# A change to a kernel

A Trainium2 kernel in raw Bass. Each change is traced through the code before it is run; then its result is given, and at the end why.

## The inputs

From the reference program:

~~~python
kernel_name = 'mk_prb_d1_jaxref_r8_1b20d5'
~~~

The reference program's inputs, by name, type and shape:

~~~text
L0_attn_hidden_states: float32 [1, 1024, 512]
L0_attn_q_weight: float32 [512, 512]
L0_attn_q_scale: float32 [512]
L0_attn_k_weight: float32 [128, 512]
L0_attn_k_scale: float32 [128]
L0_attn_v_weight: float32 [128, 512]
L0_attn_v_scale: float32 [128]
L0_attn_o_weight: float32 [512, 512]
L0_attn_o_scale: float32 [512]
L0_ffn_gate_t: int32 [1792, 512]
L0_ffn_up_t: int32 [1792, 512]
L0_ffn_down_t: int32 [512, 1792]
L0_ffn_gate_s: float32 [1792]
L0_ffn_up_s: float32 [1792]
L0_ffn_down_s: float32 [512]
~~~

## The kernel

This version passes the check below. Parts that the changes do not touch are left out, as marked.

~~~python
from contextlib import ExitStack
import concourse.bass as bass
from concourse import mybir
F32 = mybir.dt.float32
F16 = mybir.dt.float16
BF16 = mybir.dt.bfloat16
U8 = mybir.dt.uint8
ALU = mybir.AluOpType
ACT = mybir.ActivationFunctionType
AX = mybir.AxisListType
RMAX = bass.bass_isa.ReduceOp.max
P = 128
D = 16
EPS = 1e-5
SMALL = 1e-8
HUGE = 1e6
VTOP = 16384.0
TINY = 1e-30
def layer_kernel(nc, x, wq, wk, wv, wo, sq, sk, sv, so, gate, up, down, sg, su, sd, out,
                 q_scratch, k_scratch, o_scratch, r_scratch):
    T, H = x.shape
    HC = H // P
    TT = T // P
    HALF = T // 2
    NH, NKV = wq.shape[1] // D, wk.shape[1] // D
    KV = NKV * D
    REP = NH // NKV
    FT = gate.shape[0]
    QT = NH * D // P
    HPT = P // D
    TERMS = 6
    KROWS = TERMS * D
    SROWS = KROWS + 3
    UNITS = REP * HALF // P
    NQKV = (NH + 2 * NKV) * D
    SCALE = float(D) ** -0.5
    NG = NKV
    NP = NG // 2
    STEPS = 2 * TT
    FU = 2 * FT
# ... lines 41 to 58 stand in the diff
    D_OUT = [20, 24, 28]
    FILL = 4
    FILLS = [(i, f, part) for i in range(FILL) for f in range(FT) for part in range(2)]
    DBANK = [0, 1, 2, 3, 4, 5, 7, 6]
    tail = [("O", 0), ("D", 4), ("O", 1), ("D", 5), ("O", 2), ("D", 6), ("O", 3), ("D", 7)] + [("O", i) for i in range(4, 8)]
    def at(gp, s):
        gp = gp + s // (2 * STEPS)
        s = s % (2 * STEPS)
        return gp, s // STEPS, s % STEPS // TT, s % TT
    with ExitStack() as ctx:
        def sb(name, shape, dt):
            return ctx.enter_context(nc.sbuf_tensor(name, shape, dt))
        def sem(name):
            return ctx.enter_context(nc.semaphore(name))
        ps = ctx.enter_context(nc.psum_tensor("ps", [P, 8, 512], F32))
        def bank_pair(r):
            return ps[:, 2 * r:2 * r + 2, :].rearrange("p b n -> p (b n)")
# ... lines 76 to 81 stand in the diff
        rstd = sb("rstd", [P, TT], F32)
        room1 = sb("room1", [P, HC * (NQKV + H)], F32)
        wt = room1[:, 0:HC * NQKV].rearrange("p (c n) -> p c n", c=HC)
        wot = room1[:, HC * NQKV:].rearrange("p (c n) -> p c n", c=HC)
        room2 = sb("room2", [P, 2 * REP * HALF], F32)
        xp = room2[:, :].bitcast(F16).rearrange("p (a c n) -> p a c n", a=2, c=HC)
        xhi, xlo = xp[:, 0], xp[:, 1]
# ... lines 89 to 95 stand in the diff
        hb = room3[:, 4 * HALF:6 * HALF].rearrange("p (b n) -> p b n", b=2)
        oparts = room1[:, 0:QT * T].bitcast(F16).rearrange("p (t a n) -> p t a n", t=QT, a=2)
        sgn = sb("sgn", [P, HC, NQKV], F16)
        sgno = sb("sgno", [P, HC, H], F16)
        scqk = sb("scqk", [P, QT + 1], F32)
        cqk = sb("cqk", [P, QT + 1], F32)
        svb = sb("svb", [P, KV], F32)
        sob = sb("sob", [P, H], F32)
        dsb = sb("dsb", [P, H], F32)
        gsc = sb("gsc", [P, FT], F32)
        usc = sb("usc", [P, FT], F32)
        vg = sb("vg", [P, 4], F32)
        gain = sb("gain", [P, 4], F32)
        wf = sb("wf", [P, 2, 2, HC * P], F16)
        wd = sb("wd", [P, FT, H], F16)
        ffn = [room3[:, i * H:(i + 1) * H] for i in range(6)]
# ... lines 112 to 117 stand in the diff
        gb = sb("gb", [P, T], U8)
        parts = sb("parts", [P, 3, T], BF16)
        res = parts[:, :, :].rearrange("p a n -> p (a n)").bitcast(F32).rearrange("p (b n) -> p b n", b=3)
        qst = sb("qst", [P, 2, 2, REP, HALF], BF16)
        kA = sb("kA", [P, 2, T], BF16)
# ... lines 123 to 134 stand in the diff
        consts_ready = sem("consts_ready")
        kones_ready = sem("kones_ready")
        eps_ready = sem("eps_ready")
        pool_step = sem("pool_step")
        ln_step = sem("ln_step")
        stats_ready = sem("stats_ready")
        std_ready = sem("std_ready")
        xn_ready = sem("xn_ready")
        xT_ready = sem("xT_ready")
        xhi_ready = sem("xhi_ready")
        xlo_ready = sem("xlo_ready")
        sign_ready = sem("sign_ready")
        mag_ready = sem("mag_ready")
        sums_ready = sem("sums_ready")
        factor_step = sem("factor_step")
        factors_ready = sem("factors_ready")
# ... lines 151 to 154 left out
        guard_step = sem("guard_step")
# ... lines 156 to 162 left out
        vext_ready = sem("vext_ready")
# ... lines 164 to 167 left out
        up_ready = sem("up_ready")
        th_ready = sem("th_ready")
        gt_ready = sem("gt_ready")
        h_ready = sem("h_ready")
        hhi_ready = sem("hhi_ready")
        hlo_ready = sem("hlo_ready")
# ... lines 174 to 207 left out
        def normalize_io(eng, u):
            t, c0, n = NORM[u]
            for hf in range((c0 + n) // HALF):
                eng.wait_ge(osb_free[hf], 16 * (2 * t + 3))
            heads = o_scratch.rearrange("(h z d) n -> h z d n", z=2, d=D)[t * HPT:(t + 1) * HPT]
            eng.dma_start(rsum[:, u, 0:n // D],
                          heads[:, 1, 0, c0:c0 + n].rearrange("h (b n) -> h b n", b=D)).then_inc(sums_loaded[u], 16)
            if t >= 2:
                eng.wait_ge(o_split, t - 1)
            eng.dma_start(y[:, t % 2, c0:c0 + n], heads[:, 0, :, c0:c0 + n]).then_inc(num_loaded[u], 16)
            eng.wait_ge(rsum_ready, u + 1)
            rec = r_scratch[t * HPT:(t + 1) * HPT, c0:c0 + n]
            eng.dma_start(rec.rearrange("h (b n) -> h b n", b=D), rsum[:, u, 0:n // D]).then_inc(rsum_stored[u], 16)
# ... lines 221 to 223 left out
            eng.dma_start(ga[:, c0:c0 + n], rec.unsqueeze(1).to_broadcast([HPT, D, n])).then_inc(rec_loaded[u], 16)
        x_v = x.rearrange("(i p) h -> i p h", p=P)
        block = ctx.enter_context(nc.Block())
        @block.sync
        def _(sp):
            def load_queries(g, par, hf):
                src = q_scratch[bass.ds(g * REP, REP), :, :, hf * HALF:(hf + 1) * HALF]
                row = 0
                for n in (3, 2, 1):
                    sp.dma_start(qst[row:row + n * D, par, hf],
                                 src[:, 3 - n:3].rearrange("h t d n -> (t d) h n")).then_inc(q_loaded[par][hf], 16)
                    row += n * D
            def load_keys(buf, loaded, g, par):
                sp.dma_start(buf[0:KROWS, par, :],
                             k_scratch[bass.ds(g, 1)].rearrange("g t d n -> (g t d) n")).then_inc(loaded[par], 16)
            def load_shift(v, par, hf):
                sp.wait_ge(shift_ready, v + 1)
# ... lines 241 to 246 stand in the diff
            sp.sem_inc(probs_free, 2)
            sp.sem_inc(pv_free, 1)
# ... lines 249 to 257 stand in the diff
                    continue
                splits += 1
                sp.wait_ge(mid_ready, splits)
                sp.wait_ge(split_done, splits)
                if what == K_:
                    for term, part in enumerate([0, 1, 2, 0, 1, 0]):
                        sp.dma_start(k_scratch[:, term], parts[:, part, :]).then_inc(k_stored, 16)
                    sp.wait_ge(k_stored, 16 * TERMS)
# ... lines 266 to 268 left out
                else:
                    for part in range(3):
                        sp.dma_start(q_scratch[what * HPT:(what + 1) * HPT, 2 - part], parts[:, part, :]).then_inc(q_stored, 16)
                    if what == 0:
                        sp.wait_ge(q_stored, 48)
# ... lines 274 to 276 left out
            sp.wait_ge(q_stored, 48 * QT)
            load_shift(0, 0, 0)
            def half_ended(gp, s, last):
                _, par, hf, _ = at(gp, s - 1)
                v = gp * 4 + s // TT - 1
                g = gp * 2 + par
                if not last:
                    sp.wait_ge(scores_ready, (v + 1) * REP * TT)
                    load_queries(g + 2, par, hf)
                    if hf == 0:
                        sp.wait_ge(rows_ready, (g + 1) * 2 * UNITS)
# ... lines 288 to 292 left out
                sp.wait_ge(pv_free, v + 2)
                sp.dma_start(o_scratch[bass.ds(g * (REP * 2 * D), REP * 2 * D), hf * HALF:(hf + 1) * HALF],
                             osb[:, hf, :]).then_inc(osb_free[hf], 16)
            load_shift(1, 0, 1)
            for gp in range(NP - 1):
                for s in range(TT, 2 * STEPS + 1, TT):
                    half_ended(gp, s, False)
            for s in range(TT, 2 * STEPS + 1, TT):
                half_ended(NP - 1, s, True)
                if s >= STEPS + TT:
                    normalize_io(sp, QT - 1 + (s - STEPS - TT) // TT)
            for kind, i in tail:
                if kind == "O":
                    sp.wait_ge(out_ready, i + 1)
                    sp.dma_start(out.rearrange("(i p) h -> i p h", p=P)[i], ffn[i]).then_inc(out_stored, 16)
            sp.wait_ge(out_stored, 16 * TT)
        @block.gpsimd
        def _(pool):
# ... lines 311 to 316 left out
                pool.dma_start(wf[:, f % 2, 1, :], up[f]).then_inc(wf_loaded[f % 2], 16)
            nc.gpsimd.memset(ident[:, :], 0.0).then_inc(pool_step, 1)
            pool.wait_ge(pool_step, 1)
            nc.gpsimd.affine_select(out=ident[:, :], in_=ident[:, :], compare_op=ALU.not_equal, fill=1.0, base=0,
                                    pattern=[[-1, P]], channel_multiplier=1).then_inc(consts_ready, 1)
            nc.gpsimd.memset(ones[:, :], 1.0).then_inc(consts_ready, 1)
            load_ffn(0)
            load_ffn(1)
# ... lines 325 to 330 stand in the diff
                    nc.gpsimd.partition_all_reduce(vg[:, 1:2], vg[:, 0:1], P, RMAX).then_inc(vred_ready, 1)
                if kind != "F":
                    continue
                f, hf = w // 2, w % 2
                if hf == 0 and 1 <= f < FT - 1:
                    pool.wait_ge(up_ready, w)
# ... lines 337 to 345 stand in the diff
            for g in range(2, NG):
                pool.wait_ge(probs_free, 2 + STEPS * (g - 1))
                nc.gpsimd.tensor_copy(vcur[:, g % 2, :, :], vext[:, :, g, :]).then_inc(vcur_ready, 1)
            for u in range(QT - 1):
                normalize_io(pool, u)
            for i in range(TT):
                if i >= 3:
                    pool.wait_ge(res_added, i - 2)
                pool.dma_start(res[:, i % 3, :], x_v[i]).then_inc(res_loaded[i % 3], 16)
                if i >= 2:
                    add_residual(i - 2)
            for i in range(TT - 2, TT):
# ... lines 358 to 366 stand in the diff
            act.dma_start(sob[:, :], so.to_broadcast([P, H])).then_inc(vec_loaded, 16)
# ... lines 368 to 404 stand in the diff
                    act.wait_ge(vscale_ready, 1)
                    act.wait_ge(consts_ready, 3)
# ... lines 407 to 413 stand in the diff
                        act.wait_ge(k_stored, 16 * TERMS)
# ... lines 415 to 431 stand in the diff
                act.wait_ge(probs_free, step + 1)
                for r in range(REP):
                    act.wait_ge(scores_ready, step * REP + r + 1)
                    nc.scalar.activation(probs[:, s % 2, r, :], ps[:, 4 + r % 2, :], ACT.Exp,
                                         scale=SCALE).then_inc(scores_free, 1)
            def take_output(gp, s):
                _, par, hf, _ = at(gp, s - 1)
                v = gp * 4 + s // TT - 1
                act.wait_ge(probs_free, (v + 1) * TT + 2)
                act.wait_ge(osb_free[hf], 16 * (gp * 2 + par + 1))
                nc.scalar.copy(osb[:, hf, :], ps[:, 6, :]).then_inc(pv_free, 1)
            def o_high(u):
# ... lines 444 to 450 stand in the diff
                    if not (gp == NP - 1 and s == 2 * STEPS):
                        exps(gp, s)
                    if s % TT == 0:
                        take_output(gp, s)
                    if gp == NP - 1 and s in O_SPLIT:
                        o_high(O_SPLIT.index(s))
            for u in range(len(O_SPLIT), NU):
                o_high(u)
        @block.vector
        def _(dve):
            nc.vector.memset(eps[:, :], EPS).then_inc(eps_ready, 1)
            nc.vector.memset(kB[KROWS:P, :, :], 1.0).then_inc(kones_ready, 1)
# ... lines 463 to 470 stand in the diff
            def normalize(i):
                nonlocal ln
                dve.wait_ge(std_ready, i + 1)
                nc.vector.reciprocal(rstd[:, i:i + 1], std[:, i:i + 1]).then_inc(ln_step, 1)
                ln += 1
# ... lines 476 to 496 stand in the diff
                steps += 1
# ... lines 498 to 508 stand in the diff
            dve.wait_ge(gmax_ready, 1)
            step(nc.vector.tensor_scalar(gain[:, 2:3], gain[:, 1:2], 8.0, 1e-30, ALU.mult, ALU.max))
# ... lines 511 to 528 stand in the diff
            def row_max(n, hf, idx):
                dve.wait_ge(rows_ready, n + 1)
                nc.vector.tensor_reduce(nmx[:, hf, idx:idx + 1], bank_pair(idx % 2), AX.X, ALU.max,
                                        negate=True).then_inc(rows_free, 1)
            def split_max(v, hf):
                dve.wait_ge(maxT_ready, v + 1)
                nc.vector.tensor_copy(shp[:, hf, 0, :], ps[0:UNITS, 7, 0:P]).then_inc(shift_step, 1)
                dve.wait_ge(shift_step, 2 * v + 1)
                nc.vector.tensor_tensor(shr[:, :], ps[0:UNITS, 7, 0:P], shp[:, hf, 0, :], ALU.subtract).then_inc(maxT_free, 1)
                dve.wait_ge(maxT_free, v + 2)
                nc.vector.tensor_copy(shp[:, hf, 1, :], shr[:, :]).then_inc(shift_step, 1)
                dve.wait_ge(shift_step, 2 * v + 2)
                nc.vector.tensor_tensor(shp[:, hf, 2, :], shr[:, :], shp[:, hf, 1, :], ALU.subtract).then_inc(shift_ready, 1)
            splits = 0
# ... lines 543 to 558 stand in the diff
                    guard(y[:, n % 2, :], T).then_inc(guarded, 1)
                    if PROJ[n] == V_:
# ... lines 561 to 570 stand in the diff
                    f, hf = n // 2, n % 2
                    dve.wait_ge(th_ready, n + 1)
                    nc.vector.scalar_tensor_tensor(out=gt[:, n % 2, :], in0=th[:, n % 2, :], scalar=1.0,
                                                   in1=ps[:, 4 + 2 * (n % 2), :], op0=ALU.add,
                                                   op1=ALU.mult).then_inc(gt_ready, 1)
                    dve.wait_ge(gt_ready, n + 1)
                    dve.wait_ge(up_ready, n + 1)
                    if n >= 2:
                        dve.wait_ge(hlo_ready, n - 1)
                    nc.vector.scalar_tensor_tensor(out=hb[:, n % 2, :], in0=ps[:, 5 + 2 * (n % 2), :],
                                                   scalar=usc[:, f:f + 1], in1=gt[:, n % 2, :],
                                                   op0=ALU.mult, op1=ALU.mult).then_inc(h_ready, 1)
                elif kind == "V":
                    dve.wait_ge(vred_ready, 1)
                    step(nc.vector.tensor_scalar(vg[:, 2:3], vg[:, 1:2], TINY, 1.0 / VTOP, ALU.max, ALU.mult))
                    nc.vector.reciprocal(vg[:, 3:4], vg[:, 2:3]).then_inc(vscale_ready, 1)
                    nc.vector.tensor_scalar(sob[:, :], sob[:, :], vg[:, 2:3], None, ALU.mult).then_inc(vscale_ready, 1)
                elif kind == "A":
                    row_max(n, n // UNITS, n % UNITS)
                elif kind == "T":
                    split_max(0, 0)
            def step_rows(gp, s, last):
                gp_, par, hf, kt = at(gp, s)
                if not (last and (par == 1 or s == 2 * STEPS)):
                    ga_ = gp_ * 2 + par + 1
                    for j in range(2):
                        idx = 2 * kt + j
                        row_max(ga_ * (2 * UNITS) + hf * UNITS + idx, hf, idx)
                if s % TT == 0 and not (last and s >= STEPS + TT):
                    v = gp * 4 + s // TT + 1
# ... lines 601 to 606 left out
            def invert(u):
                dve.wait_ge(sums_loaded[u], 16)
                n = NORM[u][2] // D
                nc.vector.reciprocal(rsum[:, u, 0:n], rsum[:, u, 0:n]).then_inc(rsum_ready, 1)
            def normalize_output(u):
                t, c0, n = NORM[u]
                dve.wait_ge(num_loaded[u], 16)
                dve.wait_ge(rec_loaded[u], 16)
                nc.vector.tensor_tensor(y[:, t % 2, c0:c0 + n], y[:, t % 2, c0:c0 + n], ga[:, c0:c0 + n],
                                        ALU.mult).then_inc(normed, 1)
            def o_low(u):
                t, c0, n = NORM[u]
                dve.wait_ge(o_hi, u + 1)
                nc.vector.tensor_tensor(oparts[:, t, 1, c0:c0 + n], y[:, t % 2, c0:c0 + n], oparts[:, t, 0, c0:c0 + n],
                                        ALU.subtract).then_inc(o_split, 1)
            def down_out(i):
                dve.wait_ge(down_ready, i + 1)
                nc.vector.tensor_tensor(ffn[i], ps[:, DBANK[i], :], dsb[:, :], ALU.mult).then_inc(ff_ready, 1)
            def rows_out(i):
# ... lines 626 to 628 left out
                nc.vector.tensor_tensor(att[:, i % 2, :], ps[:, DBANK[i], :], sob[:, :], ALU.mult).then_inc(att_ready, 1)
                dve.wait_ge(att_ready, 2 * i + 1)
                guard(att[:, i % 2, :], H).then_inc(att_ready, 1)
# ... lines 632 to 649 left out
            invert(QT - 1)
            normalize_output(QT - 1)
            o_low(QT - 1)
            down_out(FILL - 1)
            for n, (kind, i) in enumerate(tail):
                if n == 1:
                    invert(QT)
                    normalize_output(QT)
                    o_low(QT)
                if kind == "D":
                    down_out(i)
                else:
                    rows_out(i)
        @block.tensor
        def _(pe):
# ... lines 665 to 692 stand in the diff
                if what == V_:
                    for k in range(TT):
                        for c in range(HC):
                            for xs in (xhi, xlo):
                                mm = nc.tensor.matmul(bank_pair(n % 2)[:, k * KV:(k + 1) * KV], xs[:, c, k * P:(k + 1) * P],
                                                      sgn[:, c, NH * D + KV:NQKV], start=(c == 0 and xs is xhi),
                                                      stop=(c == HC - 1 and xs is xlo))
                else:
                    c0 = NH * D if what == K_ else what * P
                    for hf in range(2):
                        for c in range(HC):
                            for xs in (xhi, xlo):
                                mm = nc.tensor.matmul(ps[:, 2 * (n % 2) + hf, :], sgn[:, c, c0:c0 + P],
                                                      xs[:, c, hf * HALF:(hf + 1) * HALF],
                                                      start=(c == 0 and xs is xhi), stop=(c == HC - 1 and xs is xlo))
                mm.then_inc(proj_ready, 1)
# ... lines 709 to 719 stand in the diff
                        for xs in (xhi, xlo):
                            mm = nc.tensor.matmul(ps[:, 4 + 2 * (w % 2) + z, :], wf[:, f % 2, z, c * P:(c + 1) * P],
                                                  xs[:, c, hf * HALF:(hf + 1) * HALF],
                                                  start=(c == 0 and xs is xhi), stop=(c == HC - 1 and xs is xlo))
                    mm.then_inc(ready, 1)
            def rows(n, par, hf, idx):
                head, qt = idx // (HALF // P), idx % (HALF // P)
                pe.wait_ge(rows_free, n + 1)
                for b in range(2):
                    mm = nc.tensor.matmul(ps[:, 2 * (idx % 2) + b, :], qst[0:KROWS, par, hf, head, qt * P:(qt + 1) * P],
# ... lines 730 to 741 stand in the diff
                    if n == 0:
                        pe.wait_ge(y_ready, len(PROJ))
                        pe.wait_ge(kA_loaded[0], 16)
                    if n % UNITS == 0:
# ... lines 746 to 752 stand in the diff
                if f == 0 and part == 0:
                    if bank < 4:
                        pe.wait_ge(wd_loaded, 16)
                        pe.wait_ge(rows_free, 2 + NG * 2 * UNITS)
                    elif bank < 6:
                        pe.wait_ge(scores_free, 2 + NG * STEPS * REP)
                    elif bank == 6:
# ... lines 760 to 762 left out
                mm = nc.tensor.matmul(ps[:, bank, :], (hhi, hlo)[part][:, f, i * P:(i + 1) * P], wd[:, f, :],
                                      start=(f == 0 and part == 0), stop=(f == FT - 1 and part == 1))
                if f == FT - 1 and part == 1:
                    mm.then_inc(down_ready, 1)
            def scores(gp, s, last):
# ... lines 768 to 781 left out
                for r in range(REP):
                    pe.wait_ge(scores_free, step_ * REP + r + 1)
                    nc.tensor.matmul(ps[:, 4 + r % 2, :], kB[0:SROWS, par, kt * P:(kt + 1) * P],
                                     qst[0:SROWS, par, hf, r, :], start=True, stop=True).then_inc(scores_ready, 1)
                    if r == 0 and with_rows:
                        for idx in (2 * kt, 2 * kt + 1):
                            rows((gp_ * 2 + par + 1) * (2 * UNITS) + hf * UNITS + idx, 1 - par, hf, idx)
                    elif r == 0:
                        for n in fill:
                            down_proj(*FILLS[n])
                    elif r == 2 and s > 0:
                        times_values(gp, s - 1)
                if kt == 0 and not (last and s >= STEPS + TT):
                    transpose_max(gp * 4 + s // TT + 1, 1 - hf)
            def times_values(gp, s):
                gp_, par, hf, kt = at(gp, s)
                step_ = gp * (2 * STEPS) + s
                if kt == 0:
                    pe.wait_ge(pv_free, gp * 4 + s // TT + 1)
                    if hf == 0:
                        pe.wait_ge(vcur_ready, gp * 2 + par + 1)
                pe.wait_ge(scores_free, 2 + (step_ + 1) * REP)
                for r in range(REP):
# ... lines 805 to 811 stand in the diff
                last = gp == NP - 1
                for s in range(2 * STEPS):
                    if last and s == 2 * STEPS - 1:
                        times_values(gp, s)
# ... lines 816 to 821 stand in the diff
                    for part in range(2):
                        mm = nc.tensor.matmul(ps[:, DBANK[i], :], oparts[:, t, part, i * P:(i + 1) * P], sgno[:, t, :],
                                              start=(t == 0 and part == 0), stop=(t == QT - 1 and part == 1))
                mm.then_inc(oproj_ready, 1)
            for kind, i in tail:
                if kind == "O":
                    out_proj(i)
                else:
                    for f in range(FT):
                        for part in range(2):
                            down_proj(i, f, part)
_INS = ["x", "wq", "wk", "wv", "wo", "sq", "sk", "sv", "so", "gate", "up", "down", "sg", "su", "sd"]
def kernel(L0_attn_hidden_states, L0_attn_q_weight, L0_attn_q_scale, L0_attn_k_weight, L0_attn_k_scale,
# ... lines 835 to 839 left out
    _, T, H = L0_attn_hidden_states.shape
    FT = L0_ffn_gate_t.shape[0] // P
    def columns(v):
        return np.ascontiguousarray(np.asarray(v).reshape(-1, P).T)
    def tiles(w):
        w = np.asarray(w).reshape(FT, P, H // P, P)
        return np.ascontiguousarray(w.transpose(0, 3, 2, 1)).reshape(FT, P, H)
# ... lines 847 to 850 left out
    arrays = {
        "x": np.ascontiguousarray(np.asarray(L0_attn_hidden_states).reshape(T, H)),
        "wq": turned(L0_attn_q_weight), "wk": turned(L0_attn_k_weight),
        "wv": turned(L0_attn_v_weight), "wo": turned(L0_attn_o_weight),
# ... lines 855 to 859 left out
    NH = arrays["wq"].shape[1] // D
    NKV = arrays["wk"].shape[1] // D
    nc = bacc.Bacc("TRN2", target_bir_lowering=False, num_devices=1)
    args = [nc.dram_tensor(n, arrays[n].shape, mybir.dt.from_np(arrays[n].dtype), kind="ExternalInput").ap() for n in _INS]
    args.append(nc.dram_tensor("out", (T, H), F32, kind="ExternalOutput").ap())
    args.append(nc.dram_tensor("q_scratch", (NH, 3, D, T), BF16, kind="Internal").ap())
    args.append(nc.dram_tensor("k_scratch", (NKV, 6, D, T), BF16, kind="Internal").ap())
    args.append(nc.dram_tensor("o_scratch", (NH * 2 * D, T), F32, kind="Internal").ap())
    args.append(nc.dram_tensor("r_scratch", (NH, T), F32, kind="Internal").ap())
    layer_kernel(nc, *args)
    r = run_bass_kernel_spmd(nc, [arrays], core_ids=[0])
    return r.results[0]["out"].reshape(1, T, H)
~~~

## The check

Each version is built for the chip and then run in the instruction-level simulator with its race detector on. The run must end, and the outputs must be finite and agree with the reference within bounds. A version can fail by a data race, a semaphore race, a deadlock, NaN or inf, wrong values, a read of memory that it has not written, or a refusal by the build. The simulator fills memory that was never written with NaN and refuses most reads of bytes that still belong to an earlier tile.

## Change 1, to the kernel above

~~~diff
--- before.py
+++ after.py
@@ -41,18 +41,22 @@
     assert KV == P and HC * P == H and QT * P == NH * D and TT % 4 == 0
     K_, V_ = "k", "v"
     PROJ = [K_, 0, V_] + list(range(1, QT))
-    order = [("P", 0), ("P", 1), ("G", 0), ("F", 0), ("P", 2), ("F", 1), ("G", 1), ("F", 2), ("F", 3),
-             ("P", 3), ("F", 4), ("G", 2), ("F", 5), ("V", 0), ("F", 6), ("P", 4), ("G", 3), ("F", 7), ("F", 8),
-             ("P", 5), ("G", 4), ("F", 9), ("F", 10), ("F", 11), ("G", 5)]
-    done = 12
-    for w in range(done, FU):
+    order = [("P", 0), ("F", 0), ("S", 0), ("P", 1), ("G", 0), ("S", 1), ("X", 0), ("F", 1), ("Y", 0), ("G", 1),
+             ("P", 2), ("F", 2), ("X", 1), ("F", 3), ("Y", 1), ("G", 2), ("P", 3), ("F", 4), ("V", 2), ("G", 3),
+             ("F", 5), ("X", 3), ("P", 4), ("F", 6), ("Y", 3), ("G", 4), ("F", 7), ("X", 4), ("P", 5), ("F", 8),
+             ("Y", 4), ("F", 9), ("G", 5), ("F", 10), ("X", 5), ("F", 11), ("Y", 5), ("F", 12)]
+    first = 13
+    before, T_AT = 0, 22
+    for w in range(first, FU):
         order += [("F", w)]
-        n = 2 * (w - done)
-        order += [("A", n), ("A", n + 1)]
-        if w == FU - 2:
+        if w == T_AT:
+            assert before >= UNITS
             order += [("T", 0)]
+        until = -(-2 * UNITS * (w + 1 - first) // (FU - first))
+        order += [("A", n) for n in range(before, until)]
+        before = until
     VY = PROJ.index(V_) % 2
-    assert n + 2 == 2 * UNITS and len(PROJ) == 6
+    assert before == 2 * UNITS and len(PROJ) == 6
     NORM = [(t, 0, T) for t in range(QT - 1)] + [(QT - 1, 0, HALF), (QT - 1, HALF, HALF)]
     NU = len(NORM)
     O_INVERT, O_NORM, O_SPLIT = [1, 9, 17], [6, 14, 22], [7, 15, 23]
@@ -76,6 +80,7 @@
         ident = sb("ident", [P, P], F32)
         ones = sb("ones", [P, P], F32)
         eps = sb("eps", [P, 1], F32)
+        warm = sb("warm", [P, 1], F32)
         stats = sb("stats", [P, 2, 6], F32)
         mv = sb("mv", [P, TT, 2], F32)
         std = sb("std", [P, TT], F32)
@@ -89,7 +94,6 @@
         probs = room2[:, :].rearrange("p (b r n) -> p b r n", b=2, r=REP)
         att = room2[:, 0:2 * H].rearrange("p (b n) -> p b n", b=2)
         room3 = sb("room3", [P, 6 * HALF], F32)
-        xin = room3[:, 0:4 * H].rearrange("p (b n) -> p b n", b=4)
         xn = room3[:, 4 * H:6 * H].rearrange("p (b n) -> p b n", b=2)
         th = room3[:, 0:2 * HALF].rearrange("p (b n) -> p b n", b=2)
         gt = room3[:, 2 * HALF:4 * HALF].rearrange("p (b n) -> p b n", b=2)
@@ -112,6 +116,7 @@
         ffn += [wf[:, :, :, :].rearrange("p a z n -> p (a z n)").bitcast(F32)[:, i * H:(i + 1) * H] for i in range(2)]
         hhi = sb("hhi", [P, FT, T], F16)
         hlo = sb("hlo", [P, FT, T], F16)
+        xin = hlo[:, :, :].rearrange("p f n -> p (f n)").bitcast(F32)[:, 0:TT * H].rearrange("p (i n) -> p i n", i=TT)
         y = sb("y", [P, 2, T], F32)
         ga = sb("ga", [P, T], F32)
         gr = sb("gr", [P, T], F32)
@@ -123,12 +128,13 @@
         kB = sb("kB", [P, 2, T], BF16)
         vext = sb("vext", [P, TT, NKV, 2 * D], F32)
         vcur = sb("vcur", [P, 2, TT, 2 * D], F32)
+        scrap = vcur[:, :, :, :].rearrange("p g k d -> p (g k d)")
         osb = sb("osb", [P, 2, HALF], F32)
         nmx = sb("nmx", [P, 2, UNITS], F32)
         shr = sb("shr", [UNITS, P], F32)
         shp = sb("shp", [UNITS, 2, 3, P], BF16)
         rsum = sb("rsum", [P, QT + 1, T // D], F32)
-        x_loaded = [sem(f"x_loaded{i}") for i in range(4)]
+        x_loaded = [sem(f"x_loaded{i}") for i in range(TT)]
         qkv_loaded = sem("qkv_loaded")
         wo_loaded = sem("wo_loaded")
         vec_loaded = sem("vec_loaded")
@@ -241,6 +247,9 @@
                 for part in range(3):
                     dst = qst[KROWS + part:KROWS + part + 1, par, hf].rearrange("p h n -> p (h n)")
                     sp.dma_start(dst, shp[:, hf, part, :]).then_inc(shift_loaded[par][hf], 16)
+            def load_weights(w_, c0):
+                sp.dma_start(wt[:, :, c0:c0 + w_.shape[1]],
+                             w_.rearrange("(c p) o -> p c o", p=P)).then_inc(qkv_loaded, 16)
             sp.sem_inc(rows_free, 2)
             sp.sem_inc(maxT_free, 1)
             sp.sem_inc(scores_free, 2)
@@ -249,9 +258,12 @@
             for b in range(2):
                 sp.sem_inc(osb_free[b], 16)
             for i in range(TT):
-                if i >= 4:
-                    sp.wait_ge(xn_ready, i - 3)
-                sp.dma_start(xin[:, i % 4, :], x_v[i]).then_inc(x_loaded[i % 4], 16)
+                sp.dma_start(xin[:, i, :], x_v[i]).then_inc(x_loaded[i], 16)
+                if i == TT // 2:
+                    load_weights(wk, NH * D)
+            load_weights(wq, 0)
+            load_weights(wv, NH * D + KV)
+            sp.dma_start(wot[:, :, :], wo.rearrange("(c p) o -> p c o", p=P)).then_inc(wo_loaded, 16)
             splits = 0
             for what in PROJ:
                 if what == V_:
@@ -325,6 +337,11 @@
             nc.gpsimd.memset(vext[:, :, :, :], 1.0).then_inc(consts_ready, 1)
             pool.wait_ge(gain_ready, 1)
             nc.gpsimd.partition_all_reduce(gain[:, 1:2], gain[:, 0:1], P, RMAX).then_inc(gmax_ready, 1)
+            def hidden_low(w):
+                f, hf = w // 2, w % 2
+                pool.wait_ge(hhi_ready, w + 1)
+                nc.gpsimd.tensor_tensor(hlo[:, f, hf * HALF:(hf + 1) * HALF], hb[:, w % 2, :],
+                                        hhi[:, f, hf * HALF:(hf + 1) * HALF], ALU.subtract).then_inc(hlo_ready, 1)
             for kind, w in order:
                 if kind == "V":
                     pool.wait_ge(vmax_ready, 1)
@@ -337,9 +354,9 @@
                     load_ffn(f + 1)
                 if w == 3:
                     pool.dma_start(wd[:, :, :], down.rearrange("(f p) h -> p f h", p=P)).then_inc(wd_loaded, 16)
-                pool.wait_ge(hhi_ready, w + 1)
-                nc.gpsimd.tensor_tensor(hlo[:, f, hf * HALF:(hf + 1) * HALF], hb[:, w % 2, :],
-                                        hhi[:, f, hf * HALF:(hf + 1) * HALF], ALU.subtract).then_inc(hlo_ready, 1)
+                if w >= 1:
+                    hidden_low(w - 1)
+            hidden_low(FU - 1)
             pool.wait_ge(vext_ready, 1)
             for g in range(2):
                 nc.gpsimd.tensor_copy(vcur[:, g, :, :], vext[:, :, g, :]).then_inc(vcur_ready, 1)
@@ -358,9 +375,8 @@
                 add_residual(i)
         @block.scalar
         def _(act):
-            for w_, c0 in ((wk, NH * D), (wq, 0), (wv, NH * D + KV)):
-                act.dma_start(wt[:, :, c0:c0 + w_.shape[1]],
-                              w_.rearrange("(c p) o -> p c o", p=P)).then_inc(qkv_loaded, 16)
+            act.wait_ge(eps_ready, 1)
+            nc.scalar.activation(warm[:, :], eps[:, :], ACT.Sqrt)
             act.dma_start(scqk[:, 0:QT], sq).then_inc(vec_loaded, 16)
             act.dma_start(scqk[:, QT:QT + 1], sk).then_inc(vec_loaded, 16)
             act.dma_start(svb[:, :], sv.to_broadcast([P, KV])).then_inc(vec_loaded, 16)
@@ -368,37 +384,40 @@
             act.dma_start(dsb[:, :], sd.to_broadcast([P, H])).then_inc(vec_loaded, 16)
             act.dma_start(gsc[:, :], sg).then_inc(vec_loaded, 16)
             act.dma_start(usc[:, :], su).then_inc(vec_loaded, 16)
-            act.dma_start(wot[:, :, :], wo.rearrange("(c p) o -> p c o", p=P)).then_inc(wo_loaded, 16)
             def xhi_copy(i):
                 act.wait_ge(xT_ready, i + 1)
                 nc.scalar.copy(xhi[:, :, i * P:(i + 1) * P],
-                               ps[:, i % 2, :].rearrange("p (c n) -> p c n", c=HC)).then_inc(xhi_ready, 1)
-            act.wait_ge(eps_ready, 1)
+                               ps[:, i % 4, :].rearrange("p (c n) -> p c n", c=HC)).then_inc(xhi_ready, 1)
             for i in range(TT):
                 act.wait_ge(stats_ready, i + 1)
                 nc.scalar.activation(std[:, i:i + 1], mv[:, i, 1:2], ACT.Sqrt, bias=eps[:, 0:1]).then_inc(std_ready, 1)
                 if i >= 1:
                     xhi_copy(i - 1)
-                if i == 2:
-                    act.wait_ge(qkv_loaded, 48)
-                    nc.scalar.activation(sgn[:, :, :], wt, ACT.Sign).then_inc(sign_ready, 1)
-                if i == 4:
-                    act.wait_ge(sign_ready, 1)
-                    nc.scalar.activation(wt, wt, ACT.Abs).then_inc(mag_ready, 1)
             xhi_copy(TT - 1)
+            act.wait_ge(qkv_loaded, 48)
+            for c0, c1 in ((NH * D, NQKV), (0, NH * D)):
+                nc.scalar.activation(sgn[:, :, c0:c1], wt[:, :, c0:c1], ACT.Sign).then_inc(sign_ready, 1)
+            act.wait_ge(sign_ready, 2)
+            nc.scalar.activation(wt, wt, ACT.Abs).then_inc(mag_ready, 1)
             act.wait_ge(wo_loaded, 16)
             nc.scalar.activation(sgno[:, :, :], wot, ACT.Sign).then_inc(sign_ready, 1)
-            act.wait_ge(sign_ready, 2)
+            act.wait_ge(sign_ready, 3)
             nc.scalar.activation(wot, wot, ACT.Abs).then_inc(mag_ready, 1)
+            def hidden_high(n):
+                f, hf = n // 2, n % 2
+                act.wait_ge(h_ready, n + 1)
+                nc.scalar.copy(hhi[:, f, hf * HALF:(hf + 1) * HALF], hb[:, n % 2, :]).then_inc(hhi_ready, 1)
             splits = 0
             for kind, n in order:
                 if kind == "P" and PROJ[n] != V_:
                     col = QT if PROJ[n] == K_ else PROJ[n]
                     act.wait_ge(proj_ready, n + 1)
-                    act.wait_ge(factors_ready, 1)
+                    act.wait_ge(factors_ready, 2)
                     if n >= 2:
                         act.wait_ge(split_done, sum(1 for m in PROJ[:n - 1] if m != V_))
                         act.wait_ge(guarded, n - 1)
+                        if PROJ[n - 2] == V_:
+                            act.wait_ge(vext_ready, 1)
                     nc.scalar.activation(y[:, n % 2, :], bank_pair(n % 2), ACT.Copy,
                                          scale=cqk[:, col:col + 1]).then_inc(y_ready, 1)
                 elif kind == "V":
@@ -407,7 +426,7 @@
                     nc.scalar.activation(vext[:, :, :, 0:D].rearrange("p k g d -> p (k g) d"),
                                          y[:, VY, :].rearrange("p (m d) -> p m d", d=D), ACT.Copy,
                                          scale=vg[:, 3:4]).then_inc(vext_ready, 1)
-                elif kind == "G" and PROJ[n] != V_:
+                elif kind == "X":
                     splits += 1
                     act.wait_ge(guarded, n + 1)
                     if splits == 2:
@@ -415,17 +434,21 @@
                     elif splits > 2:
                         act.wait_ge(q_stored, 48 * (splits - 2))
                     nc.scalar.copy(parts[:, 0, :], y[:, n % 2, :]).then_inc(hi_ready, 1)
+                elif kind == "Y":
                     act.wait_ge(rest_ready, splits)
                     nc.scalar.copy(parts[:, 1, :], gr[:, :]).then_inc(mid_ready, 1)
                 elif kind == "F":
-                    f, hf = n // 2, n % 2
+                    f = n // 2
+                    if n >= 1:
+                        hidden_high(n - 1)
                     act.wait_ge(gate_ready, n + 1)
+                    if n == 0:
+                        act.wait_ge(factors_ready, 1)
                     if n >= 2:
                         act.wait_ge(gt_ready, n - 1)
                     nc.scalar.activation(th[:, n % 2, :], ps[:, 4 + 2 * (n % 2), :], ACT.Tanh,
                                          scale=gsc[:, f:f + 1]).then_inc(th_ready, 1)
-                    act.wait_ge(h_ready, n + 1)
-                    nc.scalar.copy(hhi[:, f, hf * HALF:(hf + 1) * HALF], hb[:, n % 2, :]).then_inc(hhi_ready, 1)
+            hidden_high(FU - 1)
             def exps(gp, s):
                 _, _, _, kt = at(gp, s)
                 step = gp * (2 * STEPS) + s
@@ -444,7 +467,7 @@
                 t, c0, n = NORM[u]
                 act.wait_ge(normed, u + 1)
                 nc.scalar.copy(oparts[:, t, 0, c0:c0 + n], y[:, t % 2, c0:c0 + n]).then_inc(o_hi, 1)
-            act.wait_ge(hlo_ready, FU)
+            act.wait_ge(up_ready, FU)
             exps(0, 0)
             for gp in range(NP):
                 for s in range(1, 2 * STEPS + 1):
@@ -463,8 +486,8 @@
             ln = 0
             def x_stats(i):
                 nonlocal ln
-                dve.wait_ge(x_loaded[i % 4], 16 * (i // 4 + 1))
-                nc.vector.bn_stats(stats[:, i % 2, :], xin[:, i % 4, :]).then_inc(ln_step, 1)
+                dve.wait_ge(x_loaded[i], 16)
+                nc.vector.bn_stats(stats[:, i % 2, :], xin[:, i, :]).then_inc(ln_step, 1)
                 ln += 1
                 dve.wait_ge(ln_step, ln)
                 nc.vector.bn_aggr(mv[:, i, :], stats[:, i % 2, :]).then_inc(stats_ready, 1)
@@ -476,21 +499,22 @@
                 dve.wait_ge(ln_step, ln)
                 if i >= 2:
                     dve.wait_ge(xT_ready, i - 1)
-                nc.vector.tensor_scalar(xn[:, i % 2, :], xin[:, i % 4, :], mv[:, i, 0:1], rstd[:, i:i + 1],
+                nc.vector.tensor_scalar(xn[:, i % 2, :], xin[:, i, :], mv[:, i, 0:1], rstd[:, i:i + 1],
                                         ALU.subtract, ALU.mult).then_inc(xn_ready, 1)
             def x_low(i):
                 dve.wait_ge(xhi_ready, i + 1)
                 nc.vector.tensor_tensor(xlo[:, :, i * P:(i + 1) * P],
-                                        ps[:, i % 2, :].rearrange("p (c n) -> p c n", c=HC),
+                                        ps[:, i % 4, :].rearrange("p (c n) -> p c n", c=HC),
                                         xhi[:, :, i * P:(i + 1) * P], ALU.subtract).then_inc(xlo_ready, 1)
             x_stats(0)
-            for i in range(TT):
-                if i + 1 < TT:
-                    x_stats(i + 1)
-                normalize(i)
-                if i >= 1:
-                    x_low(i - 1)
-            x_low(TT - 1)
+            x_stats(1)
+            for i in range(TT + 2):
+                if i < TT:
+                    normalize(i)
+                if i + 2 < TT:
+                    x_stats(i + 2)
+                if i >= 2:
+                    x_low(i - 2)
             steps = 0
             def step(ins):
                 nonlocal steps
@@ -498,11 +522,6 @@
                 ins.then_inc(factor_step, 1)
                 dve.wait_ge(factor_step, steps)
             dve.wait_ge(vec_loaded, 16 * 7)
-            dve.wait_ge(sums_ready, 1)
-            step(nc.vector.tensor_scalar(cqk[:, :], ps[:, 7, 0:QT + 1], 1.0 / H, SMALL, ALU.mult, ALU.max))
-            nc.vector.tensor_tensor(cqk[:, :], cqk[:, :], scqk[:, :], ALU.mult).then_inc(factors_ready, 1)
-            step(nc.vector.tensor_scalar(ga[:, 0:KV], ps[:, 7, KV:2 * KV], 1.0 / H, SMALL, ALU.mult, ALU.max))
-            nc.vector.tensor_tensor(svb[:, :], ga[:, 0:KV], svb[:, :], ALU.mult).then_inc(factors_ready, 1)
             step(nc.vector.tensor_tensor(usc[:, :], usc[:, :], gsc[:, :], ALU.mult))
             nc.vector.tensor_reduce(gain[:, 0:1], usc[:, :], AX.X, ALU.max, apply_absolute_value=True).then_inc(gain_ready, 1)
             step(nc.vector.tensor_scalar(gsc[:, :], gsc[:, :], 0.5, None, ALU.mult))
@@ -511,18 +530,15 @@
             step(nc.vector.reciprocal(gain[:, 3:4], gain[:, 2:3]))
             step(nc.vector.tensor_scalar(usc[:, :], usc[:, :], gain[:, 3:4], 0.5, ALU.mult, ALU.mult))
             nc.vector.tensor_scalar(dsb[:, :], dsb[:, :], gain[:, 2:3], None, ALU.mult).then_inc(factors_ready, 1)
-            dve.wait_ge(sums_ready, 2)
-            step(nc.vector.tensor_scalar(ga[:, 0:H], ps[:, 6, :], 1.0 / H, SMALL, ALU.mult, ALU.max))
-            nc.vector.tensor_tensor(sob[:, :], ga[:, 0:H], sob[:, :], ALU.mult).then_inc(factors_ready, 1)
             guards = 0
             def guard(v_, n_):
                 nonlocal guards
-                mask, repl, same = gb[:, 0:n_], ga[:, 0:n_], gr[:, 0:n_]
+                mask, repl, less = gb[:, 0:n_], ga[:, 0:n_], gr[:, 0:n_]
+                nc.vector.tensor_scalar(repl, v_, 0.0, HUGE, ALU.is_gt, ALU.mult).then_inc(guard_step, 1)
+                nc.vector.tensor_scalar(less, v_, 0.0, HUGE, ALU.is_lt, ALU.mult).then_inc(guard_step, 1)
                 nc.vector.tensor_scalar(mask, v_, 0.0, 0.0, ALU.mult, ALU.not_equal).then_inc(guard_step, 1)
-                nc.vector.tensor_scalar(repl, v_, HUGE, -HUGE, ALU.min, ALU.max).then_inc(guard_step, 1)
-                nc.vector.tensor_tensor(same, v_, v_, ALU.is_equal).then_inc(guard_step, 1)
-                dve.wait_ge(guard_step, guards + 3)
-                nc.vector.tensor_tensor(repl, repl, same, ALU.mult).then_inc(guard_step, 1)
+                dve.wait_ge(guard_step, guards + 2)
+                nc.vector.tensor_tensor(repl, repl, less, ALU.subtract).then_inc(guard_step, 1)
                 guards += 4
                 dve.wait_ge(guard_step, guards)
                 return nc.vector.copy_predicated(v_, mask, repl)
@@ -543,16 +559,26 @@
             for kind, n in order:
                 if kind == "P" and PROJ[n] == V_:
                     dve.wait_ge(proj_ready, n + 1)
-                    dve.wait_ge(factors_ready, 2)
+                    dve.wait_ge(factors_ready, 3)
                     dve.wait_ge(mid_ready, splits)
                     nc.vector.tensor_tensor(y[:, n % 2, :].rearrange("p (k m) -> p k m", m=KV),
                                             bank_pair(n % 2).rearrange("p (k m) -> p k m", m=KV),
                                             svb[:, :].unsqueeze(1).to_broadcast([P, TT, KV]),
                                             ALU.mult).then_inc(y_ready, 1)
+                elif kind == "S" and n == 0:
+                    dve.wait_ge(sums_ready, 1)
+                    step(nc.vector.tensor_scalar(cqk[:, :], ps[:, 7, 0:QT + 1], 1.0 / H, SMALL, ALU.mult, ALU.max))
+                    nc.vector.tensor_tensor(cqk[:, :], cqk[:, :], scqk[:, :], ALU.mult).then_inc(factors_ready, 1)
+                    step(nc.vector.tensor_scalar(ga[:, 0:KV], ps[:, 7, KV:2 * KV], 1.0 / H, SMALL, ALU.mult, ALU.max))
+                    nc.vector.tensor_tensor(svb[:, :], ga[:, 0:KV], svb[:, :], ALU.mult).then_inc(factors_ready, 1)
+                elif kind == "S":
+                    dve.wait_ge(sums_ready, 2)
+                    step(nc.vector.tensor_scalar(scrap, ps[:, 6, :], 1.0 / H, SMALL, ALU.mult, ALU.max))
+                    nc.vector.tensor_tensor(sob[:, :], scrap, sob[:, :], ALU.mult).then_inc(factors_ready, 1)
                 elif kind == "G":
                     dve.wait_ge(y_ready, n + 1)
                     if n == 0:
-                        dve.wait_ge(factors_ready, 4)
+                        dve.wait_ge(factors_ready, 3)
                     else:
                         dve.wait_ge(guarded, n)
                         dve.wait_ge(split_done, splits)
@@ -561,10 +587,11 @@
                         dve.wait_ge(guarded, n + 1)
                         nc.vector.tensor_reduce(vg[:, 0:1], y[:, n % 2, :], AX.X, ALU.max,
                                                 apply_absolute_value=True).then_inc(vmax_ready, 1)
-                        continue
+                elif kind == "X":
                     splits += 1
                     dve.wait_ge(hi_ready, splits)
                     nc.vector.tensor_tensor(gr[:, :], y[:, n % 2, :], parts[:, 0, :], ALU.subtract).then_inc(rest_ready, 1)
+                elif kind == "Y":
                     dve.wait_ge(mid_ready, splits)
                     nc.vector.tensor_tensor(parts[:, 2, :], gr[:, :], parts[:, 1, :], ALU.subtract).then_inc(split_done, 1)
                 elif kind == "F":
@@ -665,28 +692,29 @@
             pe.wait_ge(consts_ready, 1)
             for i in range(TT):
                 pe.wait_ge(xn_ready, i + 1)
-                if i >= 2:
-                    pe.wait_ge(xlo_ready, i - 1)
+                if i >= 4:
+                    pe.wait_ge(xlo_ready, i - 3)
                 for c in range(HC):
-                    mm = nc.tensor.transpose(ps[:, i % 2, c * P:(c + 1) * P], xn[:, i % 2, c * P:(c + 1) * P], ident[:, :])
+                    mm = nc.tensor.transpose(ps[:, i % 4, c * P:(c + 1) * P], xn[:, i % 2, c * P:(c + 1) * P], ident[:, :])
                 mm.then_inc(xT_ready, 1)
-            pe.wait_ge(mag_ready, 1)
-            pe.wait_ge(consts_ready, 2)
-            for col in range(QT + 1):
-                for c in range(HC):
-                    mm = nc.tensor.matmul(ps[:, 7, col:col + 1], wt[:, c, col * P:(col + 1) * P], ones[:, 0:1],
-                                          start=(c == 0), stop=(c == HC - 1))
-            for c in range(HC):
-                mm = nc.tensor.matmul(ps[:, 7, KV:2 * KV], ones[:, :], wt[:, c, NH * D + KV:NQKV],
-                                      start=(c == 0), stop=(c == HC - 1))
-            mm.then_inc(sums_ready, 1)
-            pe.wait_ge(mag_ready, 2)
-            for c in range(HC):
-                mm = nc.tensor.matmul(ps[:, 6, :], ones[:, :], wot[:, c, :], start=(c == 0), stop=(c == HC - 1))
-            mm.then_inc(sums_ready, 1)
+            def sum_magnitudes(part):
+                pe.wait_ge(mag_ready, part + 1)
+                if part == 0:
+                    pe.wait_ge(consts_ready, 2)
+                    for col in range(QT + 1):
+                        for c in range(HC):
+                            nc.tensor.matmul(ps[:, 7, col:col + 1], wt[:, c, col * P:(col + 1) * P], ones[:, 0:1],
+                                             start=(c == 0), stop=(c == HC - 1))
+                    for c in range(HC):
+                        mm = nc.tensor.matmul(ps[:, 7, KV:2 * KV], ones[:, :], wt[:, c, NH * D + KV:NQKV],
+                                              start=(c == 0), stop=(c == HC - 1))
+                else:
+                    for c in range(HC):
+                        mm = nc.tensor.matmul(ps[:, 6, :], ones[:, :], wot[:, c, :], start=(c == 0), stop=(c == HC - 1))
+                mm.then_inc(sums_ready, 1)
             def project(n):
                 what = PROJ[n]
-                pe.wait_ge(sign_ready, 1)
+                pe.wait_ge(sign_ready, 1 if n == 0 else 2)
                 pe.wait_ge(xlo_ready, TT)
                 if n >= 2:
                     pe.wait_ge(y_ready, n - 1)
@@ -709,11 +737,11 @@
             def feed_forward(w):
                 f, hf = w // 2, w % 2
                 pe.wait_ge(wf_loaded[f % 2], 32 * (f // 2 + 1))
-                if w < 2:
+                if w == 1:
                     pe.wait_ge(factors_ready, 4)
-                else:
+                elif w >= 2:
                     pe.wait_ge(h_ready, w - 1)
-                if w == FU - 1:
+                if w == T_AT + 1:
                     pe.wait_ge(maxT_free, 2)
                 for z, ready in ((0, gate_ready), (1, up_ready)):
                     for c in range(HC):
@@ -730,12 +758,16 @@
                                           kA[0:KROWS, par, b * HALF:(b + 1) * HALF], start=True, stop=True)
                 mm.then_inc(rows_ready, 1)
             def transpose_max(v, hf):
+                if v == 1:
+                    pe.wait_ge(h_ready, FU)
                 pe.wait_ge(rows_free, 2 + (v + 1) * UNITS)
                 pe.wait_ge(maxT_free, v + 1)
                 nc.tensor.transpose(ps[0:UNITS, 7, 0:P], nmx[:, hf, :], ident[:, :]).then_inc(maxT_ready, 1)
             for kind, n in order:
                 if kind == "P":
                     project(n)
+                elif kind == "S":
+                    sum_magnitudes(n)
                 elif kind == "F":
                     feed_forward(n)
                 elif kind == "A":
@@ -746,7 +778,7 @@
                         pe.wait_ge(q_loaded[0][n // UNITS], 48)
                     rows(n, 0, n // UNITS, n % UNITS)
                 elif kind == "T":
-                    pe.wait_ge(h_ready, FU - 2)
+                    pe.wait_ge(h_ready, T_AT)
                     transpose_max(0, 0)
             def down_proj(i, f, part):
                 bank = DBANK[i]
@@ -805,7 +837,7 @@
                     mm = nc.tensor.matmul(ps[32 * r:32 * r + 32, 6, :], vcur[:, par, kt, :], probs[:, s % 2, r, :],
                                           start=(kt == 0), stop=(kt == TT - 1))
                 mm.then_inc(probs_free, 1)
-            pe.wait_ge(h_ready, FU)
+            pe.wait_ge(h_ready, FU - 1)
             pe.wait_ge(kones_ready, 1)
             scores(0, 0, False)
             for gp in range(NP):
@@ -816,6 +848,7 @@
                     else:
                         scores(gp, s + 1, last)
             def out_proj(i):
+                pe.wait_ge(sign_ready, 3)
                 pe.wait_ge(o_split, NU if i >= TT // 2 else NU - 1)
                 pe.wait_ge(ff_ready, i + 1)
                 for t in range(QT):
~~~

### Trace

1. Hunks in order.
- `order` is rebuilt with kinds S, X, Y, with `first`, `T_AT = 22`, and A entries spread by `until`.
- `warm` is added. `xin` moves from room3 to `hlo`, `scrap` aliases `vcur`, and `x_loaded` grows to TT semaphores.
- SP: all x tiles load without a wait, and wk, wq, wv, wo move to this queue.
- Pool: `hidden_low(w - 1)` trails each F, with a final one after the loop.
- Act: a warm Sqrt; transposes read bank i%4; Sign is split in two; waits on `factors_ready` are renumbered; G splits into X and Y; `hidden_high` trails; `exps` follows `up_ready`.
- DVE: the x loop is reordered; the cqk/svb and sob factors move into S entries; `guard` is rewritten; X and Y are separated.
- PE: banks i%4, `sum_magnitudes` in S, changed waits in F, T, `transpose_max`, scores and `out_proj`.

2. Shapes and `order`. A bank holds 512 F32, so H = HALF = 512, T = 1024, TT = 8. KV = 128 gives NKV = 8. Four 32-row blocks in bank 6 give REP = 4, so NH = 32, QT = 4, UNITS = 16. The old assert `n + 2 == 2 * UNITS` gives FU = 28, FT = 14. New: after w = 21, `before` = ceil(32*9/15) = 20, at least 16; after w = 27 it is 32. Both asserts hold.

3. `xin` in `hlo`. The F32 view has 14*1024/2 = 7168 elements and `xin` needs 4096. Could a low half overwrite x too early? `hidden_low(0)` waits `hhi_ready` 1, which needs `h_ready` 1, then `up_ready` 1, which PE raises only after `project(0)` waited `xlo_ready, TT`. Every normalize precedes that, so the alias is ordered.

4. Layer-norm loop. At i = 0: normalize(0), x_stats(2). At i = 2: normalize(2), x_stats(4), x_low(0). PE at i = 4 waits `xlo_ready` 1, raised by x_low(0) in trip 2, while normalize(4) is in trip 4. The last x_low(7) is in trip 9. `stats[:, i % 2]` is rewritten by x_stats(i+2) after normalize(i) waited `std_ready` i+1, which Act raises after `stats_ready` i+1. No cycle arises, and no bank is reused while being read.

5. Signs. K and V columns raise `sign_ready` to 1, Q columns to 2, wo to 3. `project(0)` uses K columns under 1, later ones wait for 2, and `out_proj` waits for 3. Abs over `wt` waits 2. These counts agree.

6. `factors_ready`, whose producer moved. Before the DVE loop one increment remains: `nc.vector.tensor_scalar(dsb[:, :], ...).then_inc(factors_ready, 1)`, value 1. The next is in `elif kind == "S" and n == 0`: cqk gives 2, svb gives 3. S 1 gives 4. None of the printed `sp.sem_inc` lines names this semaphore.

7. Can every engine reach its first S? The list begins `("P", 0), ("F", 0), ("S", 0)`.
- PE: P 0 runs once `sign_ready` is 1 and `xlo_ready` is 8, raising `proj_ready` to 1. F 0 waits only `wf_loaded[0]` and raises `gate_ready` and `up_ready` to 1. S 0 waits `mag_ready` 1 and raises `sums_ready` to 1. PE is not blocked here.
- Act: at P 0, PROJ[0] is K_, so the branch runs `act.wait_ge(proj_ready, n + 1)` and then `act.wait_ge(factors_ready, 2)`. The value is 1, so Act stops before F 0.
- DVE: P 0 is not V and matches no branch. F 0 runs `dve.wait_ge(th_ready, n + 1)`, needing 1.
- `th_ready` is raised only by the Tanh activation in Act's F branch, behind Act's P 0.
- DVE's S 0, which would raise `factors_ready` to 2, is behind DVE's F 0.

8. Could anything break that circle? Act's `wait_ge` and F 0 are in one instruction stream, and the Trainium skill's architecture overview gives each engine its own stream, synchronised with others only by semaphores. A stalled wait therefore holds what follows. Could `factors_ready` already be 2 from the prelude? The removed lines held the cqk, svb and sob increments, and the printed prelude keeps only dsb. Could `th_ready` be primed? The priming lines printed cover `rows_free`, `maxT_free`, `scores_free`, `probs_free`, `pv_free` and `osb_free`; `th_ready` is not among them. The lines left out on DVE stand in bodies such as `step_rows` and `rows_out`, after the order loop. The cycle is Act P 0 to DVE S 0 to DVE F 0 to Act F 0 to Act P 0.

9. Is it reached, or does something fail sooner? Prelude: DVE waits `gmax_ready`, which Pool raises after `gain_ready`; `vec_loaded` reaches 112 from seven Act DMAs. Act's Sqrt on `eps` waits `eps_ready`, and `warm` is read by nobody. Act's Sign waits `qkv_loaded` 48, from three SP DMAs. All are satisfiable.

10. Remaining places, briefly. The new `guard` gives HUGE, -HUGE or 0 for +inf, -inf or NaN, and the subtract waits the first two steps. T 0 writes bank 7 after `h_ready` 22, when h(21) has read it, and F 23 waits `maxT_free` 2. `scores(0, 0)` uses banks 4 and 5 after `h_ready` 27, where h(26) was the last reader. Bank 6 is first written by `times_values`, behind `scores_free` 6, which Act raises only after `hidden_high(27)`. `scrap` has 2*8*32 = 512 elements, matching H, and Pool fills `vcur` only behind `vext_ready`. `probs` over xhi/xlo is protected by `up_ready` 28. None of these fails ahead of the circle.

11. Weighing. The wait circle at the first three order entries does not depend on timing: Act needs `factors_ready` 2, DVE needs `th_ready` 1, and each is behind the other's wait. PE soon stalls too, with `project(2)` needing `y_ready` 1 at the latest. No value, race or build fault found comes earlier. The forecast is that the run never ends.

Verdict before the run: it deadlocks (chance of passing: 3 in 100).

### Result

The version deadlocked.

~~~text
DeadlockException: Deadlock detected!
simulate(): machine quiescent with 40 timeline(s) still parked — deadlock:
  core 0 I-2061: parked on SemWait { wait: SyncWait { sync_type: semaphore, id: 146, ant_name: Some("th_ready"), wait_mode: sem_ge_imm, wait_value: Some(1), wait_reg: None }, receive_overhead_ns: 7 }
  core 0 I-3275: parked on SemWait { wait: SyncWait { sync_type: semaphore, id: 126, ant_name: Some("factors_ready"), wait_mode: sem_ge_imm, wait_value: Some(4), wait_reg: None }, receive_overhead_ns: 29 }
~~~

## Trying a fix

Step 7 found it: DVE parks on `th_ready` 1 in `("F", 0)`, while Act needs `factors_ready` 2 in `("P", 0)`. The printed wait for 4 is PE's `feed_forward(1)`, a consequence. A repair can put `("S", 0)` before `("F", 0)`; no other `factors_ready` wait precedes its producer.

~~~diff
--- before.py
+++ after.py
@@ -42,5 +42,5 @@
     K_, V_ = "k", "v"
     PROJ = [K_, 0, V_] + list(range(1, QT))
-    order = [("P", 0), ("F", 0), ("S", 0), ("P", 1), ("G", 0), ("S", 1), ("X", 0), ("F", 1), ("Y", 0), ("G", 1),
+    order = [("P", 0), ("S", 0), ("F", 0), ("P", 1), ("G", 0), ("S", 1), ("X", 0), ("F", 1), ("Y", 0), ("G", 1),
              ("P", 2), ("F", 2), ("X", 1), ("F", 3), ("Y", 1), ("G", 2), ("P", 3), ("F", 4), ("V", 2), ("G", 3),
              ("F", 5), ("X", 3), ("P", 4), ("F", 6), ("Y", 3), ("G", 4), ("F", 7), ("X", 4), ("P", 5), ("F", 8),
~~~

DVE now needs only `sums_ready` 1 before raising `factors_ready` to 2 and 3, so Act passes `("P", 0)` and raises `th_ready`. `sum_magnitudes(0)` uses bank 7 and `feed_forward(0)` banks 4 and 5, so the swap brings no bank conflict. S 1 still supplies the fourth count before F 1. The risk is a race hidden so far, above all where `exps` gave up its `hlo_ready` wait; the later `vcur_ready` wait should cover that. Chance of passing: 83 in 100.

The patched version passed the check.

The run confirms that the swap ends the deadlock and that nothing hidden behind it fails the check, the `exps` wait on `up_ready` included; the patched version was not run on a chip. The patch cures the fault. It gives up one overlap: on PE, `feed_forward(0)` now stands behind `mag_ready` 1 and the sums of `sum_magnitudes(0)`, more order than PE itself needs. No run tested another hunk alone.

## Why change 1 failed

The rule comes from the code: PE, Act, DVE and Pool each walk `order` in sequence, so a wait must not need an increment that stands behind a wait for something its own engine does only later, directly or through other engines.

In the kernel before the change the same kind of Act wait was safe, because cqk and svb were computed in DVE's prelude, before any F.

A chip would hang too: the engines have separate streams joined only by semaphores, and the Trainium skill's page on hangs lists unsatisfiable waits as a cause.

The trace in hindsight. The forecast was right, and steps 6 to 8 decided it. Act's wait for `factors_ready` 2 is not among the two parks printed; it is read from the code, and the passing patch bears it out. In step 10, "first written" holds for bank 6 only after the `order` loop: `sum_magnitudes(1)` and the odd F entries write that bank earlier. Step 8 rested partly on where the left-out DVE lines stand; the deadlock settles that nothing primes `th_ready`. The failing run stopped at F0 and F1, so it did not test what steps 3 and 10 say of later entries; the patched version keeps those lines and passed.

To carry over. When a semaphore's producer moves from a prelude into a schedule list that several engines walk, recount its value at each list entry and follow each engine's blocked wait to the entry that raises it, checking that this entry is not behind a wait that needs the first engine's later output, directly or through other engines.
